# A change to a kernel

A Trainium2 kernel in raw Bass. Each change is traced through the code before it is run; then its result is given, and at the end why.

## The inputs

From the reference program:

~~~python
kernel_name = 'mk_decoder_postln_d1_seqx_r8_9555d8'
~~~

The reference program's inputs, by name, type and shape:

~~~text
x: float32 [4, 256, 256]
ctx_2048: float32 [4, 64, 256]
mask_BxS2_bk0: bool [4, 64]
L0_attn_Wq: float32 [256, 256]
L0_attn_Wk: float32 [256, 256]
L0_attn_Wv: float32 [256, 256]
L0_attn_Wo: float32 [256, 256]
L0_attn_gate: float32 [1, 16, 1, 1]
L0_xattn_norm_w: float32 [256]
L0_xattn_wq: float32 [256, 256]
L0_xattn_wk: float32 [256, 256]
L0_xattn_wv: float32 [256, 256]
L0_xattn_wo: float32 [256, 256]
L0_xattn_wg: float32 [256, 256]
L0_ffn_gate_w: float32 [64, 256]
L0_ffn_wg: float32 [64, 256, 96]
L0_ffn_wu: float32 [64, 256, 96]
L0_ffn_wd: float32 [64, 96, 256]
~~~

## The kernel

This version passes the check below. Parts that the changes do not touch are left out, as marked.

~~~python
from contextlib import ExitStack
import concourse.bass as bass
from concourse import mybir
import numpy as np
ALU = mybir.AluOpType
ACT = mybir.ActivationFunctionType
F32 = mybir.dt.float32
BF16 = mybir.dt.bfloat16
I32 = mybir.dt.int32
U8 = mybir.dt.uint8
AX = mybir.AxisListType
B, T, D = 4, 256, 256
P = 128
NT, NC = T // P, D // P
NH, HD = 16, 16
HC = NH // NC
HV = HD + 1
VW = 32
HG = P // VW
MEM = 64
E, TOPK, INNER, CAP = 64, 8, 96, 64
PAIRS = E // 2
RING = 8
LATE = 11
LATE_GRP = 4
GU_W, WD_W = 2 * 2 * NC * INNER, 2 * D
ROW = D + E + 1
NTOK = B * T
TILES = NTOK // P
ROWS = NTOK + CAP
SLOTS = E * CAP
GRING = 10
YRING = 6
CHAINS = 3
# ... lines 35 to 39 left out
W_NAMES = ("q", "k", "v", "o", "xq", "xg", "xo", "xk", "xv")
CONST = {}
# ... lines 42 to 45 left out
    CONST[_n] = slice(_at, _at + _w)
    _at += _w
CONST_W = _at
PARAM_W = NH + NC
def build(nc, x_tok, x_feat, weights, router, params, ctx_feat, mask_row, mask_col, consts,
          wgu, wd, out):
    with ExitStack() as ctx:
        def sb(name, shape, dt=F32):
            return ctx.enter_context(nc.sbuf_tensor(name, shape, dt))
# ... lines 55 to 66 left out
        w_sb = {n: carve([NC, D]) if n in ("q", "k", "v", "o") else sb(f"w_{n}", [P, NC, D]) for n in W_NAMES}
        router_sb = sb("router_sb", [P, NC, E])
        con = sb("con", [P, CONST_W])
# ... lines 70 to 74 left out
        cos, sin, ident = (con[:, CONST[n]] for n in ("cos", "sin", "ident"))
        xf = sb("xf", [P, NC, T])
        xt = sb("xt", [P, NT, D])
# ... lines 78 to 93 left out
        att_f = sb("att_f", [P, NH // HG, T])
# ... lines 95 to 98 left out
        res = sb("res", [P, NT, D])
        stats = sb("stats", [P, NT, 6])
        mv = sb("mv", [P, NT, 2])
        mhalf = sb("mhalf", [P, 8])
        nrm = sb("nrm", [P, 3, NT])
        rstd = nrm[:, 0]
        mean_of = sb("mean_of", [P, P])
        x1 = sb("x1", [P, NT, D])
        x1_f = sb("x1_f", [P, NC, T])
        xq_f = sb("xq_f", [P, NC, T])
# ... lines 109 to 112 left out
        mbias = sb("mbias", [1, B, HC, MEM], BF16)
        ones_row = sb("ones_row", [1, P], BF16)
        xk_f = sb("xk_f", [P, NC, B, MEM])
        xk_blk = sb("xk_blk", [P, NC, HC, MEM])
        xv_m = sb("xv_m", [P, B, NH, HD])
        xv_blk = sb("xv_blk", [P, B, NH // 2, 2, HD])
        xmax = sb("xmax", [P, NT, NH])
        xp = sb("xp", [P, NT, NH, MEM])
        xp_t = sb("xp_t", [P, NT, NH // 2, P])
        sgate = sb("sgate", [P, NT, D])
        rsum = sb("rsum", [P, NT, NH])
        rsum_w = sb("rsum_w", [P, NT, NH, HD])
        rsum_f = sb("rsum_f", [P, NC, T])
        xatt_f = sb("xatt_f", [P, NC, T])
        ygate = sb("ygate", [P, NT, D])
        row = sb("row", [P, NT, ROW])
        x2_f = sb("x2_f", [P, NC, T])
        lmax = sb("lmax", [P, NT])
        lbias = sb("lbias", [P, NT])
        eprob = sb("eprob", [P, NT, E])
        top = sb("top", [P, NT, TOPK])
        tsum = sb("tsum", [P, NT])
        left = sb("left", [P, NT, E])
        wrow = sb("wrow", [P, NT, E])
        keycol = sb("keycol", [P, NT])
        later = sb("later", [P, P], BF16)
        ones_sq = sb("ones_sq", [P, P], BF16)
        sel = sb("sel", [P, NT, E], BF16)
        sel_sum = sb("sel_sum", [P, NT, E], BF16)
        valid = sb("valid", [P, NT, E])
# ... lines 143 to 148 stand in the diff
        in_probs = flat.shape[1] // ROW
        gath_a = flat[:, 0:in_probs * ROW].rearrange("p (g r) -> p g r", g=in_probs)
        flat = xp[:].rearrange("p t h m -> p (t h m)")
        htanh, hgate, hid = (flat[:, i * 2 * INNER:(i + 1) * 2 * INNER].rearrange("p (g s) -> p g s", g=2)
# ... lines 153 to 181 left out
        frstd, fshift = flat[:, 8 * TILES:9 * TILES], flat[:, 9 * TILES:10 * TILES]
        fin_base = [32 * len(range(t, PAIRS - LATE, RING)) for t in range(TILES)]
        SA = ps("SA", [P, 1024])
        SB = ps("SB", [P, 1024])
# ... lines 186 to 195 stand in the diff
        PER = dict(
            xf_in=16, xt_in=16, qk_mm=1, v_mm=1, rot=2, rope=2, v_ev=1, high=1, rest_r=1, mid=1, low=1, parts_out=16,
            op_in=16 * (len(GROUPS_Q) + len(GROUPS_K)), fmin=1, fexp=1, feat=1, kfeat_mm=1, kfeat_ev=1,
            mem_mm=1, memory=1, lin_mm=1, s1_mm=GRP, s1_max=GRP, nmax_hi=1, nmax_lo=1, nmax_mm=1, nmax_rows=2, nmax_rows2=2,
            s2_mm=GRP, s2_exp=GRP, av_mm=GRP, att_ev=2, att_mm=1, r_lin=2, r_att=2, mix=2, mixed=1, mixed_mm=1, mixed_ev=1, o_mm=1,
            res1=1, stats=4, mv=4, var=4, rstd=2, x1=2, x1_mm=1, x1_ev=1,
            xq_mm=1, xq_ev=1, gate_mm=1, gate_th=2, kblk=2, x_mm=2, xmax=2, xsub=2, xexp=2,
            xpt_mm=2, xpt_ev=2, xav_mm=2, rsum=NT + 2, rsum_mm=1, rsum_ev=1, xatt=1, xo_mm=1, ygate=1, res2=1,
            x2=2, x2_mm=1, x2_ev=1, lg_mm=1, lmax=1, lbias=1, eprob=2, top=2, tsum=1,
            trec=1, left=2, wraw=1, wrow=2, sel=1, sel_sum=1, pos_mm=1, pval=3, eight=2, idx_slot=1, keycol=2,
            row_out=16, slotted=16 * NT * TOPK,
        )
        S = {n: ctx.enter_context(nc.semaphore(n)) for n in PER}
# ... lines 209 to 221 left out
            tensor=("x_mm", "s2_mm", "av_mm", "lin_mm"))
        BASE = {n: 1 for names in SEEDED.values() for n in names}
        def seed(eng, names):
            for n in names:
                eng.sem_inc(S[n], 1)
        def need(eng, name, b, k=None):
            eng.wait_ge(S[name], b * PER[name] + (PER[name] if k is None else k) + BASE.get(name, 0))
            if eng is nc.sync:
                passed(eng, "passed")
        def prev(eng, name, b):
            eng.wait_ge(S[name], b * PER[name] + BASE[name])
            if eng is nc.sync:
# ... lines 234 to 246 stand in the diff
            eng.dma_start(gu_p, wgu[p]).then_inc(sem, 16)
            eng.dma_start(wd_p, wd[p]).then_inc(sem, 16)
        block = ctx.enter_context(nc.Block())
        @block.sync
        def _(sp):
            seed(sp, SEEDED["sync"])
            sp.dma_start(xf[:], x_feat[0]).then_inc(S["xf_in"], 16)
            sp.dma_start(w_sb["k"][:], weights[1]).then_inc(S["wqk_in"], 16)
            sp.dma_start(con[:], consts).then_inc(S["consts"], 16)
            sp.dma_start(w_sb["v"][:], weights[2]).then_inc(S["wv_in"], 16)
# ... lines 257 to 261 left out
            def iteration(a, b, c):
# ... lines 263 to 265 left out
                if c is not None:
# ... lines 267 to 283 left out
                    if a is None:
                        sp.wait_ge(S["zeroed"], 2)
                        sp.dma_start(xin_d.rearrange("(p s) r -> s p r", s=P),
                                     zeros[:].unsqueeze(1).broadcast_to([P, PAIRS, ROW])).then_inc(S["zero_out"], 16)
                        for n in range(CHAINS):
                            sp.dma_start(acc_d[n].rearrange("(p r) d -> p r d", p=P),
                                         zeros[:, 0:D].unsqueeze(1).broadcast_to([P, 2 * ROWS // P, D])
                                         ).then_inc(S["zero_out"], 16)
# ... lines 292 to 307 stand in the diff
                sp.dma_start(gath(p), xin_d[p * P:(p + 1) * P]).then_inc(S["gath"][p % GRING], 16)
            need(sp, "slotted", B - 1)
            for p in range(GRING):
                load_rows(p)
            follows = {(p - LATE - RING if p - LATE - RING < RING else p - RING): p for p in range(RING + LATE, PAIRS)}
# ... lines 313 to 333 left out
        def _(pool):
# ... lines 335 to 347 left out
            def norm_scale(b, ln):
# ... lines 349 to 351 left out
                else:
# ... lines 353 to 355 left out
                    nc.gpsimd.tensor_scalar(nrm[:, 1], mv[:, :, 1], HD * (1.0 + 1e-6), HD * 1e-11, ALU.mult, ALU.add
                                            ).then_inc(S["var"], 1)
                    nc.gpsimd.tensor_scalar(nrm[:, 2], mv[:, :, 1], 4.0 * (1.0 + 1e-6), 4e-11, ALU.mult, ALU.add
                                            ).then_inc(S["var"], 1)
                nc.gpsimd.tensor_scalar(rstd, mv[:, :, 1], 1e-5, None, ALU.add).then_inc(S["var"], 1)
                need(pool, "var", b, 2 + ln)
                if ln == 1:
                    nc.gpsimd.tensor_tensor(nrm[:].rearrange("p k t -> p (k t)"), nrm[:].rearrange("p k t -> p (k t)"),
# ... lines 364 to 403 stand in the diff
                pool.wait_ge(S["yw"], p + 1)
                if p >= CHAINS:
                    pool.wait_ge(S["scat"][p % CHAINS], 16 * (p // CHAINS))
                nc.gpsimd.indirect_dma_start(acc_d[p % CHAINS], bass.IndirectOffsetOnAxis(ap=idx_out[:, p:p + 1], axis=0),
                                             yw[:, p % YRING, :], None, bounds_check=2 * ROWS - 1, oob_is_err=True,
                                             compute_op=ALU.add).then_inc(S["scat"][p % CHAINS], 16)
# ... lines 410 to 417 left out
        def _(act):
# ... lines 419 to 433 left out
            def iteration(a, b, c):
                def exp_group(g):
# ... lines 436 to 438 left out
                    nc.scalar.activation(probs[:, g % 2].rearrange("p a k t -> p (a k t)"), slot[g % 2][:], ACT.Exp,
                                         scale=HD ** -0.5).then_inc(S["s2_exp"], 1)
                def features_exp():
                    need(act, "fmin", c)
                    nc.scalar.activation(rot_a[:], rot_a[:], ACT.Exp).then_inc(S["fexp"], 1)
                def high_part():
                    need(act, "rope", c)
                    prev(act, "parts_out", c)
                    nc.scalar.activation(parts[:, :, 0], qk[:], ACT.Copy).then_inc(S["high"], 1)
                def middle_part():
                    need(act, "rest_r", c)
                    nc.scalar.activation(parts[:, :, 1], rest[:], ACT.Copy).then_inc(S["mid"], 1)
                def context_weights_exp(t):
                    need(act, "xsub", b, t + 1)
# ... lines 453 to 459 stand in the diff
                    nc.scalar.activation(rsum_f[:].rearrange("p c t -> p (c t)"), M[:, 1, :], ACT.Copy).then_inc(S["rsum_ev"], 1)
                def router_rows():
                    need(act, "x2_mm", b)
                    nc.scalar.activation(x2_f[:].rearrange("p c t -> p (c t)"), M[:, 0, :], ACT.Copy).then_inc(S["x2_ev"], 1)
                def router_exp():
                    need(act, "lbias", b)
                    need(act, "rstd", b)
                    for t in range(NT):
                        nc.scalar.activation(eprob[:, t], M[:, 1, t * E:(t + 1) * E], ACT.Exp,
                                             bias=lbias[:, t:t + 1], scale=nrm[:, 0, t:t + 1]).then_inc(S["eprob"], 1)
                if b is not None:
                    need(act, "x1_mm", b)
                    nc.scalar.activation(x1_f[:].rearrange("p c t -> p (c t)"), M[:, 0, :], ACT.Copy).then_inc(S["x1_ev"], 1)
                    need(act, "xq_mm", b)
                    nc.scalar.activation(xq_f[:].rearrange("p c t -> p (c t)"), M[:, 1, :], ACT.Copy).then_inc(S["xq_ev"], 1)
                    need(act, "gate_mm", b)
# ... lines 476 to 487 stand in the diff
                        nc.scalar.activation(q_op[SPLIT_ROWS:P, 4 * i:4 * i + 4],
                                             SB[0:32, 0:512].bitcast(BF16)[:, 0:T].unsqueeze(1).broadcast_to([32, 4, T]),
                                             ACT.Copy).then_inc(S["nmax_rows"], 1)
                    exp_group(0)
                    exp_group(1)
                    if b is not None:
                        context_weights_exp(1)
# ... lines 495 to 502 stand in the diff
                    exp_group(2)
                if c is not None:
                    features_exp()
# ... lines 506 to 532 left out
                if c is not None:
                    need(act, "kfeat_mm", c)
                    nc.scalar.activation(kfeat_tok[:].rearrange("p t d -> p (t d)"), O[:, 1, :], ACT.Copy).then_inc(S["kfeat_ev"], 1)
                if c is not None and a is None:
                    setup()
                if a is not None:
                    need(act, "mixed_mm", a)
                    nc.scalar.activation(mixed_f[:].rearrange("p c t -> p (c t)"), SB[:, 0:512], ACT.Copy).then_inc(S["mixed_ev"], 1)
                if b is not None:
# ... lines 542 to 548 stand in the diff
                    act.wait_ge(S["gu_mm"], p + 1)
                    if p >= 2:
                        act.wait_ge(S["hgate"], p - 1)
                    nc.scalar.activation(htanh[:, p % 2, :], M[:, p % 2, 0:INNER], ACT.Tanh, scale=0.5).then_inc(S["htanh"], 1)
                if 2 <= i <= PAIRS + 1:
# ... lines 554 to 557 left out
                    nc.scalar.activation(hid_f[:, p % 2, :], slot[p % 2][0:INNER, 512:512 + P], ACT.Copy).then_inc(S["hid_ev"], 1)
# ... lines 559 to 570 left out
        def _(dve):
# ... lines 572 to 612 left out
            def statistics(b, ln):
# ... lines 614 to 618 left out
                for t in range(NT):
                    nc.vector.bn_aggr(mv[:, t], stats[:, t]).then_inc(S["mv"], 1)
            def normalized(b, ln, dst, x_sem):
                need(dve, "mv", b, NT * ln)
                need(dve, "rstd", b, ln)
                for t in range(NT):
                    nc.vector.tensor_scalar(dst[:, t, 0:D], res[:, t], mv[:, t, 0:1], rstd[:, t:t + 1],
# ... lines 626 to 632 stand in the diff
                                        ALU.subtract).then_inc(S["xsub"], 1)
            def iteration(a, b, c):
                def score_max(g):
                    need(dve, "s1_mm", a, g + 1)
                    nc.vector.tensor_reduce(nmax[:, 2 * g:2 * g + 2, :].rearrange("p h t -> p (h t)"),
                                            slot[g % 2][:].rearrange("p (n k) -> p n k", k=T), AX.X, ALU.max,
                                            negate=True).then_inc(S["s1_max"], 1)
                def rotate():
                    need(dve, "qk_mm", c)
                    prev(dve, "feat", c)
                    src = O[:].rearrange("p a (c t) -> p (a c) t", c=NC)
# ... lines 644 to 677 left out
                def weight_sum(t):
                    need(dve, "xexp", b, t + 1)
                    nc.vector.tensor_reduce(rsum[:, t], xp[:, t], AX.X, ALU.add).then_inc(S["rsum"], 1)
                    if t == NT - 1:
                        need(dve, "rsum", b, NT)
                        nc.vector.reciprocal(rsum[:], rsum[:]).then_inc(S["rsum"], 1)
                        need(dve, "rsum", b, NT + 1)
                        nc.vector.tensor_copy(rsum_w[:], rsum[:].unsqueeze(3).broadcast_to([P, NT, NH, HD])).then_inc(S["rsum"], 1)
                def context_out():
                    need(dve, "xav_mm", b)
                    need(dve, "rsum_ev", b)
                    nc.vector.tensor_tensor(xatt_f[:].rearrange("p c t -> p (c t)"), M[:, 0, :],
                                            rsum_f[:].rearrange("p c t -> p (c t)"), ALU.mult).then_inc(S["xatt"], 1)
# ... lines 691 to 704 left out
                    nc.vector.tensor_copy(row[:, :, D + E], keycol[:]).then_inc(S["keycol"], 1)
                    normalized(b, 2, row, "x2")
                def router_max():
                    need(dve, "lg_mm", b)
                    nc.vector.tensor_reduce(lmax[:], M[:, 1, 0:NT * E].rearrange("p (t e) -> p t e", e=E), AX.X, ALU.max,
                                            negate=True).then_inc(S["lmax"], 1)
                    need(dve, "lmax", b)
                    need(dve, "rstd", b)
                    nc.vector.tensor_tensor(lbias[:], lmax[:], rstd, ALU.mult).then_inc(S["lbias"], 1)
# ... lines 714 to 719 left out
                    nc.vector.tensor_reduce(tsum[:], top[:], AX.X, ALU.add).then_inc(S["tsum"], 1)
# ... lines 721 to 725 left out
                    nc.vector.tensor_scalar(sel[:], left[:], 0.0, None, ALU.is_lt).then_inc(S["sel"], 1)
# ... lines 727 to 735 left out
                    nc.vector.tensor_scalar(keycol[:], keycol[:], 2.0 * T, None, ALU.add).then_inc(S["keycol"], 1)
                def slots():
                    need(dve, "pos_mm", b)
                    pos = M[:, 1, 256:256 + NT * E]
                    nc.vector.scalar_tensor_tensor(valid[:].rearrange("p t e -> p (t e)"), pos, float(CAP),
                                                   sel[:].rearrange("p t e -> p (t e)"), ALU.is_lt, ALU.mult
                                                   ).then_inc(S["pval"], 1)
                    nc.vector.scalar_tensor_tensor(place_val[:], pos.rearrange("p (t e) -> p t e", t=NT), -1.0,
                                                   con[:, CONST["base_slot"]].unsqueeze(1).broadcast_to([P, NT, E]),
                                                   ALU.mult, ALU.add).then_inc(S["pval"], 1)
                    need(dve, "pval", b, 2)
                    nc.vector.tensor_tensor(place_val[:], place_val[:], valid[:], ALU.mult).then_inc(S["pval"], 1)
                    need(dve, "pval", b)
                    for t in range(NT):
                        nc.vector.max(eight[:, t], place_val[:, t]).then_inc(S["eight"], 1)
                    need(dve, "eight", b)
                    nc.vector.tensor_scalar(idx_slot[:], eight[:], -1.0, float(SLOTS), ALU.mult, ALU.add).then_inc(S["idx_slot"], 1)
                    nc.vector.tensor_tensor(sel_sum[:], sel_sum[:], sel[:], ALU.add).then_inc(S["sel_sum"], 1)
# ... lines 754 to 810 left out
                if a is not None:
                    need(dve, "o_mm", a)
                    need(dve, "xt_in", a)
                    nc.vector.tensor_tensor(res[:].rearrange("p t d -> p (t d)"), SB[:, 512:1024],
                                            xt[:].rearrange("p t d -> p (t d)"), ALU.add).then_inc(S["res1"], 1)
                    statistics(a, 1)
                if b is not None:
                    slots()
                if c is not None:
# ... lines 820 to 826 stand in the diff
                    p = i
                    dve.wait_ge(S["gath"][p % GRING], 16 * (p // GRING + 1))
                    nc.vector.tensor_scalar(idx_out[:, p:p + 1], gath(p)[:, D + E:ROW], half, None, ALU.add
                                            ).then_inc(S["idx_out"], 1)
# ... lines 831 to 833 left out
                    nc.vector.tensor_copy(xin[:, p % 2].rearrange("p c s -> p (c s)"), O[:, p % 2, 0:D]).then_inc(S["xin"], 1)
# ... lines 835 to 879 left out
        def _(pe):
            seed(pe, SEEDED["tensor"])
            def mm(o, l, r, start=True, stop=True):
                return nc.tensor.matmul(o, l, r, start=start, stop=stop)
# ... lines 884 to 912 left out
            def project_tok(dst, wname, src):
                for t in range(NT):
                    for c in range(NC):
                        i = mm(dst[:, t * D:(t + 1) * D], src[:, c, t * P:(t + 1) * P], w_sb[wname][:, c], c == 0, c == NC - 1)
                return i
# ... lines 918 to 922 left out
            def iteration(a, b, c):
# ... lines 924 to 963 left out
                def weighted(g):
                    if g == 0:
                        need(pe, "mix", a, 1)
                        if c is not None:
                            need(pe, "rot", c)
                    need(pe, "s2_exp", a, g + 1)
                    for k in range(NT):
                        for i in range(2):
                            h = 2 * g + i
                            r, q = h % HG, h // HG
                            m = mm(O[r * VW:(r + 1) * VW, q // 2, (q % 2) * T:(q % 2 + 1) * T], vaug[:, k, h, :],
                                   probs[:, g % 2, i, k, :], k == 0, k == NT - 1)
                    m.then_inc(S["av_mm"], 1)
# ... lines 977 to 982 left out
                def queries():
                    need(pe, "xf_in", c)
                    if a is not None:
                        need(pe, "mix", a, 1)
                    if b is not None:
                        need(pe, "gate_th", b)
                    project(O[:, 0, :], "q", xf)
# ... lines 990 to 1014 left out
                def memory_read():
                    need(pe, "memory", c)
                    for t in range(NT):
                        for n in range(NC):
                            i = mm(O[:, t, n * HC * HV:(n + 1) * HC * HV], feat[:, 0, n, t * P:(t + 1) * P], memory[:, n])
                    i.then_inc(S["lin_mm"], 1)
                def context_scores(t):
# ... lines 1022 to 1040 stand in the diff
                    for j in range(NH // 2):
                        i = nc.tensor.transpose(dst[:, j // 4, (j % 4) * P:(j % 4 + 1) * P],
                                                xp[:, t, 2 * j:2 * j + 2, :].rearrange("p h m -> p (h m)"), ident)
                    i.then_inc(S["xpt_mm"], 1)
# ... lines 1045 to 1051 left out
                def weight_sums_turned():
                    need(pe, "rsum", b)
                    need(pe, "xpt_ev", b)
                    for t in range(NT):
                        for n in range(NC):
                            i = nc.tensor.transpose(M[:, 1, n * T + t * P:n * T + (t + 1) * P],
                                                    rsum_w[:, t, n * HC:(n + 1) * HC].rearrange("p h d -> p (h d)"), ident)
                    i.then_inc(S["rsum_mm"], 1)
                def context_out():
                    need(pe, "xatt", b)
                    need(pe, "rsum_ev", b)
                    project_tok(M[:, 1, :], "xo", xatt_f).then_inc(S["xo_mm"], 1)
# ... lines 1064 to 1066 left out
                def router_scores():
                    need(pe, "x2_ev", b)
                    for t in range(NT):
                        for n in range(NC):
                            i = mm(M[:, 1, t * E:(t + 1) * E], x2_f[:, n, t * P:(t + 1) * P], router_sb[:, n], n == 0, n == NC - 1)
                    i.then_inc(S["lg_mm"], 1)
                def slot_counts():
                    need(pe, "sel", b)
                    prev(pe, "sel_sum", b)
                    pe.wait_ge(S["k_rows"], 3)
                    for t in range(NT):
                        dst = M[:, 1, 256 + t * E:256 + (t + 1) * E]
                        mm(dst, later[:], sel[:, t], True, False)
                        if t == 1:
                            mm(dst, ones_sq[:], sel[:, 0], False, False)
                        mm(dst, ones_sq[:], sel_sum[:, 0], False, False)
                        i = mm(dst, ones_sq[:], sel_sum[:, 1], False, True)
                    i.then_inc(S["pos_mm"], 1)
# ... lines 1085 to 1109 left out
                if c is not None and b is None:
                    queries()
                if a is not None:
                    first(7)
# ... lines 1114 to 1122 stand in the diff
                    maxima_turned()
                if c is not None and b is not None:
                    queries()
                if a is not None:
# ... lines 1127 to 1169 left out
                if a is not None:
# ... lines 1171 to 1175 left out
                    project_tok(SB[:, 512:1024], "o", mixed_f).then_inc(S["o_mm"], 1)
# ... lines 1177 to 1179 left out
                    memory_products()
                if c is not None and a is None:
                    setup()
                if c is not None:
# ... lines 1184 to 1191 stand in the diff
                    if i >= 2:
                        pe.wait_ge(S["xin"], i - 1)
                    for c in range(NC):
                        m = nc.tensor.transpose(O[:, i % 2, c * P:(c + 1) * P], gath(i)[:, c * P:(c + 1) * P], ident)
# ... lines 1196 to 1227 left out
def lay_out(i):
# ... lines 1229 to 1247 left out
    con = np.zeros((P, CONST_W), f)
# ... lines 1249 to 1276 left out
~~~

## The check

Each version is built for the chip and then run in the instruction-level simulator with its race detector on. The run must end, and the outputs must be finite and agree with the reference within bounds. A version can fail by a data race, a semaphore race, a deadlock, NaN or inf, wrong values, a read of memory that it has not written, or a refusal by the build. The simulator fills memory that was never written with NaN and refuses most reads of bytes that still belong to an earlier tile. The race detector takes semaphore waits and drains, with what follows from them, as order. Queue order serves between TensorE's matmuls and transposes, except in the row-tile case below; on another engine it does not order a compute instruction's write after an earlier compute instruction's read, whatever the distance. It also counts as data races, when nothing orders them, two engines on one PSUM bank and 32-partition quadrant, reads included; two matmuls from different row tiles of one tiling mode into one bank and quadrant; and two Pool instructions in which different Q7 cores both read or both write the same 16 partitions, the cores being counted from each operand's start partition. A wait on an engine's compute instruction covers its earlier compute instructions. Most reads of SBUF or PSUM bytes last written under another tensor's name are refused, padding included.

## Change 1, to the kernel above

~~~diff
--- before.py
+++ after.py
@@ -143,6 +143,8 @@
         place_val = sb("place_val", [P, NT, E])
         eight = sb("eight", [P, NT, TOPK])
         idx_slot = sb("idx_slot", [P, NT, TOPK], I32)
+        idx_last = sb("idx_last", [P, NT, TOPK], I32)
+        row_last = att_f[:].rearrange("p g t -> p (g t)")[:, 0:NT * ROW].rearrange("p (t r) -> p t r", t=NT)
         idx_out = sb("idx_out", [P, PAIRS], I32)
         zeros = sb("zeros", [P, ROW])
         flat = probs[:].rearrange("p a b k t -> p (a b k t)")
@@ -186,10 +188,12 @@
         O = ps("O", [P, 2, 512])
         M = ps("M", [P, 2, 512])
         slot = (SA, SB)
-        def gate_place(a):
-            return O[:, 0, :] if a is not None else SA[:, 0:512]
-        def context_place(a, t):
-            return M if a is not None or t == 0 else O
+        def work_of(t):
+            return (M[:], SA[:].rearrange("p (a c) -> p a c", a=2))[t]
+        def scores_of(t):
+            return (O[:], SB[:].rearrange("p (a c) -> p a c", a=2))[t]
+        def by_feature(cols):
+            return cols.rearrange("p (c t) -> p c t", c=NC)
         part_d = nc.dram_tensor("part_d", [B, 2, 3, P, NC, T], BF16, kind="Internal").ap()
         xin_d = nc.dram_tensor("xin_d", [SLOTS, ROW], F32, kind="Internal").ap()
         acc_d = [nc.dram_tensor(f"acc_d{c}", [2 * ROWS, D], F32, kind="Internal").ap() for c in range(CHAINS)]
@@ -234,13 +238,13 @@
                 passed(eng, "passed")
         def passed(eng, which="passed"):
             eng.sem_inc(S[which], 1)
-        def pipelined(eng, iteration):
+        def pipelined(iteration, last_batch):
             iteration(None, None, 0)
             iteration(0, None, 1)
             for a in range(1, B - 1):
                 iteration(a, a - 1, a + 1)
             iteration(B - 1, B - 2, None)
-            iteration(None, B - 1, None)
+            last_batch(B - 1)
         def load_pair(eng, p):
             gu_p, wd_p = place(p)
             sem, _ = loaded(p)
@@ -292,16 +296,21 @@
                 if a is not None and b is None:
                     for p in range(RING):
                         load_pair(sp, p)
-                if b is not None and a is None:
-                    need(sp, "o_mm", b)
-                    for p in range(RING, RING + LATE):
-                        load_pair(sp, p)
-                if b is not None:
-                    need(sp, "x2", b)
-                    sp.wait_ge(S["zero_out"], 16 * (1 + CHAINS))
-                    sp.dma_start(acc_d[0][0:2 * NTOK].rearrange("(b t p h) d -> b h p t d", t=NT, p=P, h=2)[b, 0],
-                                 row[:, :, 0:D]).then_inc(S["row_out"], 16)
-            pipelined(sp, iteration)
+                if b is not None:
+                    rows_out(b, row)
+            def rows_out(b, rows):
+                need(sp, "x2", b)
+                sp.wait_ge(S["zero_out"], 16 * (1 + CHAINS))
+                sp.dma_start(acc_d[0][0:2 * NTOK].rearrange("(b t p h) d -> b h p t d", t=NT, p=P, h=2)[b, 0],
+                             rows[:, :, 0:D]).then_inc(S["row_out"], 16)
+            def last_batch(b):
+                need(sp, "res1", b)
+                sp.dma_start(xt[:], x_tok[b + 1]).then_inc(S["xt_in"], 16)
+                need(sp, "o_mm", b)
+                for p in range(RING, RING + LATE):
+                    load_pair(sp, p)
+                rows_out(b, row_last)
+            pipelined(iteration, last_batch)
             sp.wait_ge(S["xf_in"], 16 * (B + 1))
             sp.wait_ge(S["xt_in"], 16 * (B + 1))
             def load_rows(p):
@@ -364,40 +373,67 @@
                                             mhalf[:, 0:3 * NT], ALU.pow).then_inc(S["rstd"], 1)
                 else:
                     nc.gpsimd.tensor_tensor(rstd, rstd, mhalf[:, 0:NT], ALU.pow).then_inc(S["rstd"], 1)
-            def into_slots(b):
+            def context_keys(b):
+                prev(pool, "x_mm", b)
+                for n in range(NC):
+                    nc.gpsimd.tensor_tensor(
+                        xk_blk[:, n], xk_f[:, n, bass.ds(b, 1), :].broadcast_to([P, HC, MEM]),
+                        con[:, CONST["xhead_of_row"]].unsqueeze(2).broadcast_to([P, HC, MEM]), ALU.mult
+                    ).then_inc(S["kblk"], 1)
+            def into_slots(b, idx, rows, tiles, ranks=range(TOPK)):
+                for t in tiles:
+                    for k in ranks:
+                        nc.gpsimd.indirect_dma_start(
+                            xin_d, bass.IndirectOffsetOnAxis(ap=idx[:, t, k:k + 1], axis=0), rows[:, t, :], None,
+                            bounds_check=SLOTS - 1, oob_is_err=False).then_inc(S["slotted"], 16)
+            def rows_ready(b):
                 if b == 0:
                     pool.wait_ge(S["zero_out"], 16 * (1 + CHAINS))
                 need(pool, "idx_slot", b)
                 need(pool, "wrow", b)
                 need(pool, "x2", b)
                 need(pool, "keycol", b, 1)
-                for t in range(NT):
-                    for k in range(TOPK):
-                        nc.gpsimd.indirect_dma_start(
-                            xin_d, bass.IndirectOffsetOnAxis(ap=idx_slot[:, t, k:k + 1], axis=0), row[:, t, :], None,
-                            bounds_check=SLOTS - 1, oob_is_err=False).then_inc(S["slotted"], 16)
             def iteration(a, b, c):
                 if b is not None:
                     norm_scale(b, 1)
-                    pool.wait_ge(S["xk_ev"], 1)
-                    pool.wait_ge(S["consts"], 16)
-                    prev(pool, "x_mm", b)
-                    for n in range(NC):
-                        nc.gpsimd.tensor_tensor(
-                            xk_blk[:, n], xk_f[:, n, bass.ds(b, 1), :].broadcast_to([P, HC, MEM]),
-                            con[:, CONST["xhead_of_row"]].unsqueeze(2).broadcast_to([P, HC, MEM]), ALU.mult
-                        ).then_inc(S["kblk"], 1)
+                    if b == 0:
+                        pool.wait_ge(S["xk_ev"], 1)
+                        pool.wait_ge(S["consts"], 16)
+                        context_keys(b)
                     if b >= 1:
-                        into_slots(b - 1)
+                        rows_ready(b - 1)
+                        into_slots(b - 1, idx_slot, row, range(NT))
                 if c is not None:
                     need(pool, "high", c)
                     nc.gpsimd.tensor_tensor(rest[:], qk[:], parts[:, :, 0], ALU.subtract).then_inc(S["rest_r"], 1)
                     need(pool, "mid", c)
                     nc.gpsimd.tensor_tensor(parts[:, :, 2], rest[:], parts[:, :, 1], ALU.subtract).then_inc(S["low"], 1)
                 if b is not None:
+                    context_keys(b + 1)
                     norm_scale(b, 2)
-            pipelined(pool, iteration)
-            into_slots(B - 1)
+            def norm_scale_of(b, t):
+                need(pool, "mv", b, NT + t + 1)
+                if t == 0:
+                    need(pool, "x1", b)
+                nc.gpsimd.tensor_scalar(rstd[:, t:t + 1], mv[:, t, 1:2], 1e-5, None, ALU.add).then_inc(S["var"], 1)
+                need(pool, "var", b, 4 + t)
+                nc.gpsimd.tensor_tensor(rstd[:, t:t + 1], rstd[:, t:t + 1], mhalf[:, 0:1], ALU.pow).then_inc(S["rstd"], 1)
+            def last_batch(b):
+                norm_scale(b, 1)
+                rows_ready(b - 1)
+                into_slots(b - 1, idx_slot, row, (0,))
+                into_slots(b - 1, idx_slot, row, (1,), range(0, 3))
+                norm_scale_of(b, 0)
+                into_slots(b - 1, idx_slot, row, (1,), range(3, 5))
+                norm_scale_of(b, 1)
+                into_slots(b - 1, idx_slot, row, (1,), range(5, TOPK))
+                for t in range(NT):
+                    need(pool, "idx_slot", b, t + 1)
+                    need(pool, "wrow", b, t + 1)
+                    need(pool, "x2", b, t + 1)
+                    need(pool, "keycol", b, 1)
+                    into_slots(b, idx_last, row_last, (t,))
+            pipelined(iteration, last_batch)
             pool.wait_ge(S["row_out"], 16 * B + 1)
             def scatter(p):
                 pool.wait_ge(S["idx_out"], p + 1)
@@ -453,7 +489,7 @@
                     nc.scalar.activation(xp[:, t], xp[:, t], ACT.Exp, scale=nrm[:, 1, t:t + 1]).then_inc(S["xexp"], 1)
                 def context_turned(t):
                     need(act, "xpt_mm", b, t + 1)
-                    nc.scalar.activation(xp_t[:, t].rearrange("p j q -> p (j q)"), context_place(a, t)[:].rearrange("p a c -> p (a c)"),
+                    nc.scalar.activation(xp_t[:, t].rearrange("p j q -> p (j q)"), M[:].rearrange("p a c -> p (a c)"),
                                          ACT.Copy).then_inc(S["xpt_ev"], 1)
                 def weight_sums_moved():
                     need(act, "rsum_mm", b)
@@ -476,12 +512,9 @@
                     prev(act, "ygate", b)
                     need(act, "rstd", b, 1)
                     for t in range(NT):
-                        nc.scalar.activation(sgate[:, t], gate_place(a)[:, t * D:(t + 1) * D], ACT.Tanh, scale=nrm[:, 2, t:t + 1]
+                        nc.scalar.activation(sgate[:, t], O[:, 0, :][:, t * D:(t + 1) * D], ACT.Tanh, scale=nrm[:, 2, t:t + 1]
                                              ).then_inc(S["gate_th"], 1)
                     context_weights_exp(0)
-                    if a is None:
-                        context_weights_exp(1)
-                        context_turned(0)
                 if a is not None:
                     need(act, "nmax_mm", a)
                     for i in range(2):
@@ -495,8 +528,6 @@
                         context_turned(0)
                 if b is not None:
                     context_turned(1)
-                    if a is None:
-                        weight_sums_moved()
                 if c is not None:
                     high_part()
                 if a is not None:
@@ -542,7 +573,44 @@
                     router_exp()
                 if a is not None and c is not None:
                     values()
-            pipelined(act, iteration)
+            def last_batch(b):
+                def moved(ready, dst, src, sem, t):
+                    need(act, ready, b, t + 1)
+                    nc.scalar.activation(dst[:, :, t * P:(t + 1) * P], by_feature(src), ACT.Copy).then_inc(S[sem], 1)
+                def weights_exp(t):
+                    need(act, "xsub", b, t + 1)
+                    nc.scalar.activation(xp[:, t], xp[:, t], ACT.Exp, scale=nrm[:, 1, t:t + 1]).then_inc(S["xexp"], 1)
+                def gate_tanh(t):
+                    need(act, "gate_mm", b, t + 1)
+                    nc.scalar.activation(sgate[:, t], work_of(t)[:, 0, 0:D], ACT.Tanh, scale=nrm[:, 2, t:t + 1]
+                                         ).then_inc(S["gate_th"], 1)
+                def weights_moved(t):
+                    need(act, "xpt_mm", b, t + 1)
+                    nc.scalar.activation(xp_t[:, t].rearrange("p j q -> p (j q)"), scores_of(t).rearrange("p a c -> p (a c)"),
+                                         ACT.Copy).then_inc(S["xpt_ev"], 1)
+                def router_exp(t):
+                    need(act, "lbias", b, t + 1)
+                    nc.scalar.activation(eprob[:, t], scores_of(t)[:, 1, 0:E], ACT.Exp,
+                                         bias=lbias[:, t:t + 1], scale=nrm[:, 0, t:t + 1]).then_inc(S["eprob"], 1)
+                for t in range(NT):
+                    moved("x1_mm", x1_f, work_of(t)[:, 0, 0:D], "x1_ev", t)
+                for t in range(NT):
+                    moved("xq_mm", xq_f, work_of(t)[:, 1, 0:D], "xq_ev", t)
+                prev(act, "ygate", b)
+                need(act, "rstd", b, 1)
+                weights_exp(0)
+                gate_tanh(0)
+                weights_moved(0)
+                weights_exp(1)
+                gate_tanh(1)
+                moved("rsum_mm", rsum_f, work_of(0)[:, 1, D:2 * D], "rsum_ev", 0)
+                weights_moved(1)
+                moved("rsum_mm", rsum_f, work_of(1)[:, 1, D:2 * D], "rsum_ev", 1)
+                for t in range(NT):
+                    moved("x2_mm", x2_f, scores_of(t)[:, 0, 0:D], "x2_ev", t)
+                for t in range(NT):
+                    router_exp(t)
+            pipelined(iteration, last_batch)
             for i in range(PAIRS + 3):
                 if 1 <= i <= PAIRS:
                     p = i - 1
@@ -626,7 +694,7 @@
                                             ALU.subtract, ALU.mult).then_inc(S[x_sem], 1)
             def scores_less_max(a, b, t):
                 need(dve, "x_mm", b, t + 1)
-                sc = context_place(a, t)[:].rearrange("p a c -> p (a c)").rearrange("p (h m) -> p h m", m=MEM)
+                sc = M[:].rearrange("p a c -> p (a c)").rearrange("p (h m) -> p h m", m=MEM)
                 nc.vector.tensor_reduce(xmax[:, t], sc, AX.X, ALU.max).then_inc(S["xmax"], 1)
                 need(dve, "xmax", b, t + 1)
                 nc.vector.tensor_tensor(xp[:, t], sc, xmax[:, t].unsqueeze(2).broadcast_to([P, NH, MEM]),
@@ -820,7 +888,98 @@
                     memory_heads()
                 if b is None and a is None:
                     folded()
-            pipelined(dve, iteration)
+            def last_batch(b):
+                def less_max(t):
+                    need(dve, "x_mm", b, t + 1)
+                    sc = scores_of(t).rearrange("p a c -> p (a c)").rearrange("p (h m) -> p h m", m=MEM)
+                    nc.vector.tensor_reduce(xmax[:, t], sc, AX.X, ALU.max).then_inc(S["xmax"], 1)
+                    need(dve, "xmax", b, t + 1)
+                    nc.vector.tensor_tensor(xp[:, t], sc, xmax[:, t].unsqueeze(2).broadcast_to([P, NH, MEM]),
+                                            ALU.subtract).then_inc(S["xsub"], 1)
+                def weight_sum(t):
+                    need(dve, "xexp", b, t + 1)
+                    nc.vector.tensor_reduce(rsum[:, t], xp[:, t], AX.X, ALU.add).then_inc(S["rsum"], 1)
+                def weight_scale(t):
+                    need(dve, "rsum", b, 3 * t + 1)
+                    nc.vector.reciprocal(rsum[:, t], rsum[:, t]).then_inc(S["rsum"], 1)
+                    need(dve, "rsum", b, 3 * t + 2)
+                    nc.vector.tensor_copy(rsum_w[:, t], rsum[:, t].unsqueeze(2).broadcast_to([P, NH, HD])).then_inc(S["rsum"], 1)
+                def context_out(t):
+                    need(dve, "xav_mm", b, t + 1)
+                    need(dve, "rsum_ev", b, t + 1)
+                    nc.vector.tensor_tensor(xatt_f[:, :, t * P:(t + 1) * P], by_feature(work_of(t)[:, 1, 0:D]), rsum_f[:, :, t * P:(t + 1) * P],
+                                            ALU.mult).then_inc(S["xatt"], 1)
+                def residual(t):
+                    need(dve, "xo_mm", b, t + 1)
+                    nc.vector.scalar_tensor_tensor(ygate[:, t], sgate[:, t], 1.0, work_of(t)[:, 0, 0:D], ALU.add, ALU.mult
+                                                   ).then_inc(S["ygate"], 1)
+                    need(dve, "ygate", b, t + 1)
+                    nc.vector.scalar_tensor_tensor(res[:, t], ygate[:, t], 0.5, x1[:, t], ALU.mult, ALU.add).then_inc(S["res2"], 1)
+                def moments(t):
+                    need(dve, "res2", b, t + 1)
+                    nc.vector.bn_stats(stats[:, t], res[:, t]).then_inc(S["stats"], 1)
+                    need(dve, "stats", b, NT + t + 1)
+                    nc.vector.bn_aggr(mv[:, t], stats[:, t]).then_inc(S["mv"], 1)
+                def router_max(t):
+                    need(dve, "lg_mm", b, t + 1)
+                    nc.vector.tensor_reduce(lmax[:, t:t + 1], scores_of(t)[:, 1, 0:E], AX.X, ALU.max, negate=True
+                                            ).then_inc(S["lmax"], 1)
+                    need(dve, "lmax", b, t + 1)
+                    need(dve, "rstd", b, 2 + t)
+                    nc.vector.tensor_tensor(lbias[:, t:t + 1], lmax[:, t:t + 1], rstd[:, t:t + 1], ALU.mult).then_inc(S["lbias"], 1)
+                    need(dve, "mv", b, NT + t + 1)
+                    nc.vector.tensor_scalar(row_last[:, t, 0:D], res[:, t], mv[:, t, 0:1], rstd[:, t:t + 1],
+                                            ALU.subtract, ALU.mult).then_inc(S["x2"], 1)
+                def chosen(t):
+                    need(dve, "eprob", b, t + 1)
+                    nc.vector.max(top[:, t], eprob[:, t]).then_inc(S["top"], 1)
+                    need(dve, "top", b, t + 1)
+                    nc.vector.match_replace(left[:, t], top[:, t], eprob[:, t], -1.0).then_inc(S["left"], 1)
+                    nc.vector.tensor_reduce(tsum[:, t:t + 1], top[:, t], AX.X, ALU.add).then_inc(S["tsum"], 1)
+                    need(dve, "left", b, t + 1)
+                    nc.vector.tensor_scalar(sel[:, t], left[:, t], 0.0, None, ALU.is_lt).then_inc(S["sel"], 1)
+                    need(dve, "tsum", b, t + 1)
+                    nc.vector.reciprocal(tsum[:, t:t + 1], tsum[:, t:t + 1]).then_inc(S["trec"], 1)
+                    nc.vector.scalar_tensor_tensor(wrow[:, t], left[:, t], 0.0, eprob[:, t], ALU.is_lt, ALU.mult).then_inc(S["wraw"], 1)
+                    need(dve, "trec", b, t + 1)
+                    need(dve, "wraw", b, t + 1)
+                    nc.vector.tensor_scalar(row_last[:, t, D:D + E], wrow[:, t], tsum[:, t:t + 1], None, ALU.mult
+                                            ).then_inc(S["wrow"], 1)
+                def slots(t):
+                    need(dve, "pos_mm", b, t + 1)
+                    pos = work_of(t)[:, 1, 0:E]
+                    nc.vector.scalar_tensor_tensor(valid[:, t], pos, float(CAP), sel[:, t], ALU.is_lt, ALU.mult).then_inc(S["pval"], 1)
+                    nc.vector.scalar_tensor_tensor(place_val[:, t], pos, -1.0, con[:, CONST["base_slot"]], ALU.mult, ALU.add
+                                                   ).then_inc(S["pval"], 1)
+                    need(dve, "pval", b, 3 * t + 2)
+                    nc.vector.tensor_tensor(place_val[:, t], place_val[:, t], valid[:, t], ALU.mult).then_inc(S["pval"], 1)
+                    need(dve, "pval", b, 3 * t + 3)
+                    nc.vector.max(eight[:, t], place_val[:, t]).then_inc(S["eight"], 1)
+                    need(dve, "eight", b, t + 1)
+                    nc.vector.tensor_scalar(idx_last[:, t], eight[:, t], -1.0, float(SLOTS), ALU.mult, ALU.add).then_inc(S["idx_slot"], 1)
+                normalized(b, 1, x1, "x1")
+                dve.wait_ge(S["first_key"], 1)
+                need(dve, "keycol", b - 1)
+                nc.vector.tensor_copy(row_last[:, :, D + E], keycol[:]).then_inc(S["keycol"], 1)
+                less_max(0)
+                less_max(1)
+                weight_sum(0)
+                weight_scale(0)
+                weight_sum(1)
+                context_out(0)
+                weight_scale(1)
+                residual(0)
+                context_out(1)
+                moments(0)
+                residual(1)
+                moments(1)
+                router_max(0)
+                chosen(0)
+                router_max(1)
+                slots(0)
+                chosen(1)
+                slots(1)
+            pipelined(iteration, last_batch)
             half = con[:, CONST["half_of_row"]][:, 1:2]
             for i in range(PAIRS + 1):
                 if i < PAIRS:
@@ -1022,19 +1181,17 @@
                     need(pe, "kblk", b)
                     if t == 0:
                         need(pe, "xq_ev", b)
-                    elif a is not None:
+                    else:
                         need(pe, "xsub", b, t)
-                    dst = context_place(a, t)
+                    dst = M
                     for n in range(NC):
                         mm(dst[:, n, :], xq_f[:, n, t * P:(t + 1) * P], xk_blk[:, n], True, False)
                         i = mm(dst[:, n, :], ones_row[:], mbias[:, bass.ds(b, 1)].rearrange("o b h m -> o (b h m)"), False, True)
                     i.then_inc(S["x_mm"], 1)
                 def context_turned(t):
                     need(pe, "xexp", b, t + 1)
-                    dst = context_place(a, t)
-                    if a is None:
-                        need(pe, "xsub", b, t + 1)
-                    elif t == 0:
+                    dst = M
+                    if t == 0:
                         need(pe, "xsub", b)
                     else:
                         need(pe, "xpt_ev", b, t)
@@ -1114,9 +1271,7 @@
                 if b is not None:
                     if a is not None:
                         need(pe, "mix", a, 1)
-                    if a is None:
-                        context_scores(1)
-                    project_tok(gate_place(a), "xg", x1_f).then_inc(S["gate_mm"], 1)
+                    project_tok(O[:, 0, :], "xg", x1_f).then_inc(S["gate_mm"], 1)
                 if a is not None:
                     if b is not None:
                         context_scores(1)
@@ -1184,8 +1339,100 @@
                     memory_read()
                 if a is None and b is None:
                     folded()
+            def last_batch(b):
+                def turned(ready, dst, src, sem, t):
+                    need(pe, ready, b, t + 1)
+                    for n in range(NC):
+                        i = nc.tensor.transpose(dst[:, n * P:(n + 1) * P], src[:, t, n * P:(n + 1) * P], ident)
+                    i.then_inc(S[sem], 1)
+                def queries(t):
+                    need(pe, "x1_ev", b, t + 1)
+                    for o in range(NC):
+                        for n in range(NC):
+                            i = mm(work_of(t)[:, 1, o * P:(o + 1) * P], w_sb["xq"][:, n, o * P:(o + 1) * P], x1_f[:, n, t * P:(t + 1) * P],
+                                   n == 0, n == NC - 1)
+                    i.then_inc(S["xq_mm"], 1)
+                def scores(t):
+                    need(pe, "kblk", b)
+                    need(pe, "xq_ev", b, t + 1)
+                    dst = scores_of(t)
+                    for n in range(NC):
+                        mm(dst[:, n, :], xq_f[:, n, t * P:(t + 1) * P], xk_blk[:, n], True, False)
+                        i = mm(dst[:, n, :], ones_row[:], mbias[:, bass.ds(b, 1)].rearrange("o b h m -> o (b h m)"), False, True)
+                    i.then_inc(S["x_mm"], 1)
+                def tokens_projected(w, src, sem, t):
+                    for n in range(NC):
+                        i = mm(work_of(t)[:, 0, 0:D], src[:, n, t * P:(t + 1) * P], w_sb[w][:, n], n == 0, n == NC - 1)
+                    i.then_inc(S[sem], 1)
+                def weights_turned(t):
+                    need(pe, "xsub", b, t + 1)
+                    need(pe, "xexp", b, t + 1)
+                    dst = scores_of(t)
+                    for j in range(NH // 2):
+                        i = nc.tensor.transpose(dst[:, j // 4, (j % 4) * P:(j % 4 + 1) * P],
+                                                xp[:, t, 2 * j:2 * j + 2, :].rearrange("p h m -> p (h m)"), ident)
+                    i.then_inc(S["xpt_mm"], 1)
+                def weighted(t):
+                    need(pe, "xpt_ev", b, t + 1)
+                    for n in range(NC):
+                        for r in range(HG):
+                            j = n * HG + r
+                            i = mm(work_of(t)[r * VW:(r + 1) * VW, 1, n * P:(n + 1) * P],
+                                   xv_blk[:, bass.ds(b, 1), j].rearrange("p b e v -> p (b e v)"), xp_t[:, t, j, :])
+                    i.then_inc(S["xav_mm"], 1)
+                def weight_sums_turned(t):
+                    need(pe, "rsum", b, 3 * t + 3)
+                    for n in range(NC):
+                        i = nc.tensor.transpose(work_of(t)[:, 1, D + n * P:D + (n + 1) * P],
+                                                rsum_w[:, t, n * HC:(n + 1) * HC].rearrange("p h d -> p (h d)"), ident)
+                    i.then_inc(S["rsum_mm"], 1)
+                def context_out(t):
+                    need(pe, "gate_th", b, t + 1)
+                    need(pe, "xatt", b, t + 1)
+                    tokens_projected("xo", xatt_f, "xo_mm", t)
+                def router_scores(t):
+                    need(pe, "x2_ev", b, t + 1)
+                    for n in range(NC):
+                        i = mm(scores_of(t)[:, 1, 0:E], x2_f[:, n, t * P:(t + 1) * P], router_sb[:, n], n == 0, n == NC - 1)
+                    i.then_inc(S["lg_mm"], 1)
+                def slot_counts(t):
+                    need(pe, "sel", b, t + 1)
+                    dst = work_of(t)[:, 1, 0:E]
+                    mm(dst, later[:], sel[:, t], True, False)
+                    if t == 1:
+                        mm(dst, ones_sq[:], sel[:, 0], False, False)
+                    mm(dst, ones_sq[:], sel_sum[:, 0], False, False)
+                    mm(dst, ones_sq[:], sel_sum[:, 1], False, True).then_inc(S["pos_mm"], 1)
+                need(pe, "res1", b)
+                for t in range(NT):
+                    for n in range(NC):
+                        i = nc.tensor.transpose(work_of(t)[:, 0, n * P:(n + 1) * P], res[:, t, n * P:(n + 1) * P], ident)
+                    i.then_inc(S["x1_mm"], 1)
+                prev(pe, "eprob", b)
+                prev(pe, "pval", b)
+                queries(0)
+                queries(1)
+                scores(0)
+                scores(1)
+                tokens_projected("xg", x1_f, "gate_mm", 0)
+                weights_turned(0)
+                tokens_projected("xg", x1_f, "gate_mm", 1)
+                weighted(0)
+                weight_sums_turned(0)
+                weights_turned(1)
+                context_out(0)
+                weighted(1)
+                weight_sums_turned(1)
+                turned("res2", scores_of(0)[:, 0], res, "x2_mm", 0)
+                context_out(1)
+                router_scores(0)
+                turned("res2", scores_of(1)[:, 0], res, "x2_mm", 1)
+                router_scores(1)
+                prev(pe, "sel_sum", b)
+                slot_counts(0)
+                slot_counts(1)
             pe.wait_ge(S["wqk_in"], 32)
-            pipelined(pe, iteration)
+            pipelined(iteration, last_batch)
             for i in range(PAIRS + 3):
                 if i < PAIRS:
                     pe.wait_ge(S["gath"][i % GRING], 16 * (i // GRING + 1))
~~~

### Trace

1. The diff, in order.
 - SBUF: adds `idx_last` and `row_last`, a view of `att_f`. PSUM: `gate_place` and `context_place` give way to `work_of` (M, SA) and `scores_of` (O, SB). `pipelined` ends in `last_batch(B-1)`.
 - SP: `rows_out`; a `last_batch` that loads `xt` and the late pairs.
 - Pool: `context_keys` runs one batch ahead; `into_slots` is split; `norm_scale_of` works per tile.
 - ACT, DVE and PE: branches for `a is None` go; each gets a per-tile last batch.

2. Space and views. `idx_last` adds 2*8*4 = 64 bytes per partition. `att_f` holds 4*256 = 1024 floats and `row_last` takes 2*321 = 642, so it fits under one tensor name. Columns 0:256 come from the `x2` write, 256:320 from `wrow`, 320 from the `keycol` copy, so every byte is written before a row is sent.

3. Does the `row_last` write hit a late read of `att_f`? DVE writes it after `need(dve, "o_mm", a)` for batch 3. `o_mm` follows the attention matmuls on PE, and PE's `mixed_ev` wait stands behind ACT's copy. Those readers are finished. Whether hidden views in the expert phase use `att_f` is not printed; `load_rows` starts only after `need(sp, "slotted", B - 1)`.

4. SP. `x_tok[b + 1]` is x_tok[4] for b=3: out of bounds? The passing code waits `xt_in` for 16*(B+1) = 80, five loads, of which the fifth is this one; `xf_in` has the same count. The waits `res1`, `o_mm`, `x2` have their increments.

5. Pool keys. `context_keys(0)` runs at b=0, then `context_keys(b+1)` gives 1, 2, 3 at b=0, 1, 2. Each waits `prev(x_mm, b+1)`, i.e. 2(b+1)+1, so both score tiles of batch b are done before `xk_blk` changes. `kblk` reaches 8 for batch 3. The wait sits ahead of `norm_scale(b,2)`, but the scores of batch b do not need that norm, and the `low` part for c is issued before it. No cycle.

6. Pool norms, b=3. `norm_scale(3,1)` brings `var` to 12+3 and `rstd` to 6+1. `norm_scale_of(3,0)` waits `mv` at 12+3, adds `var` to 16 and waits for 16; tile 1 goes to 17 and waits for 17. `rstd` becomes 8, then 9, matching DVE's `need(rstd, b, 2 + t)`. Could rstd[:,t] be overwritten while `normalized` reads it? `need(pool, "x1", b)` closes this. The operands are [P,1] SBUF floats, legal for Pool.

7. PSUM on entry. M bank 0: PE waited `x2_ev` of batch 2 in `router_scores`. M bank 1: `prev(pe,"eprob",3)` and `prev(pe,"pval",3)` stand before `queries(0)`; `lmax` reads precede `eprob`. SA: the last exps are covered by `s2_exp` in `weighted`, and DVE's later reads come before `res1`. SB 0:512 is behind `mixed_ev`, SB 512:1024 behind `res1`. O: DVE's reads come before `res1`. `prev` indexes `BASE` directly, so both names must be seeded; those lines are left out, and the reuse of M from batch to batch in the old code calls for the same waits.

8. PSUM inside, tile 0. x1 transposes fill M0; `x1_ev` 1; queries fill M1 0:256; `xq_ev` 1; scores fill O; gate fills M0 after `x1_ev`. `weights_turned(0)` overwrites O after `xsub` 1, which covers both DVE reads. `weighted(0)` overwrites M1 after `xq_ev`; turned sums use M1 256:512. ACT reads that bank after `rsum_mm` 1, and DVE after `rsum_ev` 1, so the two do not collide. `context_out(0)` rewrites M0 after `gate_th` 1. The x2 transpose enters O0 and logits O1, both after `xpt_ev` 1. ACT's `router_exp` reads O1 behind `lbias`, hence behind DVE's max. `slot_counts(0)` writes M1 after `sel` 1, later than `xatt` 1. Tile 1 repeats this on SA and SB.

9. Accumulation bits. By the Trainium skill's PSUM page, `first_mm` clears the bank's bits for its quadrants, not data. Each group in `queries`, `scores` and `slot_counts` ends before the next start in that bank. `weighted` writes 32-partition outputs with full K, so it is column tiles, not row tiles.

10. Counters. `rsum`: sum 0 →1, reciprocal waits 1 →2, copy waits 2 →3; sum 1 →4, then waits 4 and 5, ending at 6. PE waits 3 and 6. `pval`: waits 2, 3, then 5, 6. Names with PER 1 (`trec`, `wraw`, `tsum`, `sel`, `xatt`, `lg_mm`, `idx_slot`) get two increments and are waited as 3+t+1, right for each tile. `stats` and `mv` start at 2 of batch 3 and go to 4. `keycol`: DVE waits 6, copy makes 7, Pool waits 7.

11. Deadlock order. PE stops at `weights_turned(0)` for `xexp` 1; ACT gives it after DVE's `less_max(0)`. `weighted(0)` gets `xpt_ev` 1. `weights_turned(1)` needs `xexp` 2, issued by ACT before `rsum_ev`. `context_out(0)` on DVE needs `rsum_ev` 1, available before `xpt_mm` 2. `weight_scale(1)` precedes `residual(0)`, so PE's `weight_sums_turned(1)` gets `rsum` 6 while DVE waits for `xo_mm` 1. PE's wait for `res2` 1 comes after `xo_mm` 1; `xatt` 2 follows from `rsum_ev` 2. ACT takes `x2_ev` 2 before `router_exp(0)`, and `res2` 2 comes before `router_max(0)`. All closes.

12. Same-engine write after read on DVE. `mv` is read by `normalized` and rewritten in `moments`: the `res2` self-wait covers it. `res` is rewritten after the `ygate` self-wait, and after `xo_mm` for PE's transposes. `xp` and `xmax` have PE's `x_mm`, behind `res1`. `lbias` of batch 2 is covered by an earlier DVE wait; `eprob`, which ACT rewrites, is covered by ACT's wait for `lbias`. `sgate` reaches DVE through PE's `gate_th` wait. `rsum_f` is rewritten behind `rsum_mm`, itself behind DVE's `rsum`.

13. Slot scatter. `idx_last` and `row_last` are separate from batch 2's buffers, so batch 2's transfers in flight are untouched. Scatter totals remain 16 per batch, 256 increments each, and SP waits for all. Batch 3 per tile waits `idx_slot`, `wrow`, `x2` and `keycol`.

14. Weighing: no fault was met. The riskiest access is the `row_last` write over `att_f`, closed by `need(dve, "o_mm", a)`; residual risk lies in the hidden seed list and hidden expert-phase waits. The forecast is a pass.

Verdict before the run: it passes the check (chance of passing: 80 in 100).

### Result

The version passed the check. It also gave the right result on a Trainium2 chip.

## Why change 1 passed

A near version failed with a data race:

~~~text
PsumBankConflict: PSUM bank conflict (core 0): Activation READ(M) and the earlier PE WRITE(M) both use PSUM bank 6, partitions 0-31, and nothing orders them: the earlier instruction is PE instruction #783 and engine Activation is only synchronized with PE instructions through #781.
Prior Instruction I-3685 :  PE Matmult out=[dt.float32@M_set+384:[[1024, 128], [1, 128]]] in=[dt.float32@con_set+512:[[869, 128], [1, 128]], dt.float32@res_set+384:[[512, 128], [1, 128]]] start_tensor_calc=True stop_tensor_calc=True is_transpose=True tile_size=(128, 128) tile_position=(0, 0)  update:S[x1_mm]++1
[cut]
~~~

From that version to this one (the hunks that bear on the fault; 12 others are left out):

~~~diff
--- before.py
+++ after.py
@@ -189,8 +189,10 @@
         M = ps("M", [P, 2, 512])
         slot = (SA, SB)
-        def tile_of(bank, t):
-            return bank.rearrange("p (c t) -> p c t", c=NC)[:, :, t * P:(t + 1) * P]
+        def work_of(t):
+            return (M[:], SA[:].rearrange("p (a c) -> p a c", a=2))[t]
         def scores_of(t):
-            return (O, SB[:].rearrange("p (a c) -> p a c", a=NC))[t]
+            return (O[:], SB[:].rearrange("p (a c) -> p a c", a=2))[t]
+        def by_feature(cols):
+            return cols.rearrange("p (c t) -> p c t", c=NC)
         part_d = nc.dram_tensor("part_d", [B, 2, 3, P, NC, T], BF16, kind="Internal").ap()
         xin_d = nc.dram_tensor("xin_d", [SLOTS, ROW], F32, kind="Internal").ap()
@@ -575,5 +577,5 @@
                 def moved(ready, dst, src, sem, t):
                     need(act, ready, b, t + 1)
-                    nc.scalar.activation(tile_of(dst[:].rearrange("p c t -> p (c t)"), t), tile_of(src, t), ACT.Copy).then_inc(S[sem], 1)
+                    nc.scalar.activation(dst[:, :, t * P:(t + 1) * P], by_feature(src), ACT.Copy).then_inc(S[sem], 1)
                 def weights_exp(t):
                     need(act, "xsub", b, t + 1)
@@ -581,18 +583,18 @@
                 def gate_tanh(t):
                     need(act, "gate_mm", b, t + 1)
-                    nc.scalar.activation(sgate[:, t], SA[:, t * D:(t + 1) * D], ACT.Tanh, scale=nrm[:, 2, t:t + 1]
+                    nc.scalar.activation(sgate[:, t], work_of(t)[:, 0, 0:D], ACT.Tanh, scale=nrm[:, 2, t:t + 1]
                                          ).then_inc(S["gate_th"], 1)
                 def weights_moved(t):
                     need(act, "xpt_mm", b, t + 1)
-                    nc.scalar.activation(xp_t[:, t].rearrange("p j q -> p (j q)"), scores_of(t)[:].rearrange("p a c -> p (a c)"),
+                    nc.scalar.activation(xp_t[:, t].rearrange("p j q -> p (j q)"), scores_of(t).rearrange("p a c -> p (a c)"),
                                          ACT.Copy).then_inc(S["xpt_ev"], 1)
                 def router_exp(t):
                     need(act, "lbias", b, t + 1)
-                    nc.scalar.activation(eprob[:, t], O[:, 0, t * E:(t + 1) * E], ACT.Exp,
+                    nc.scalar.activation(eprob[:, t], scores_of(t)[:, 1, 0:E], ACT.Exp,
                                          bias=lbias[:, t:t + 1], scale=nrm[:, 0, t:t + 1]).then_inc(S["eprob"], 1)
                 for t in range(NT):
-                    moved("x1_mm", x1_f, M[:, 0, :], "x1_ev", t)
+                    moved("x1_mm", x1_f, work_of(t)[:, 0, 0:D], "x1_ev", t)
                 for t in range(NT):
-                    moved("xq_mm", xq_f, M[:, 1, :], "xq_ev", t)
+                    moved("xq_mm", xq_f, work_of(t)[:, 1, 0:D], "xq_ev", t)
                 prev(act, "ygate", b)
                 need(act, "rstd", b, 1)
@@ -1404,5 +1407,5 @@
                 for t in range(NT):
                     for n in range(NC):
-                        i = nc.tensor.transpose(tile_of(M[:, 0, :], t)[:, n], res[:, t, n * P:(n + 1) * P], ident)
+                        i = nc.tensor.transpose(work_of(t)[:, 0, n * P:(n + 1) * P], res[:, t, n * P:(n + 1) * P], ident)
                     i.then_inc(S["x1_mm"], 1)
                 prev(pe, "eprob", b)
~~~

Tile-by-tile work could most easily have broken at the first overlap of the two tiles. PE transposes tile 0, adds to `x1_mm`, and goes straight on to tile 1. ACT waits only for `need(act, ready, b, t + 1)`, so its copy of tile 0 may run beside PE's tile-1 transposes.

In the near version both tiles used `M[:, 0, :]`. Tile 1 with n=1 started at column 128 + 256 = 384, the message's `M_set+384`, updating `x1_mm`. ACT was synchronized through #781, the write was #783, and both used bank 6. The message does not print the ACT instruction; it is likely the tile-0 `moved("x1_mm", ...)` copy. Disjoint columns did not help. The rule comes from the check's text and the PSUM skill page: two engines on one bank and quadrant must be ordered, reads included.

Here `work_of` returns M for tile 0 and SA for tile 1, so the tile-1 transposes leave M alone. Reuse within a tile has its own waits: `x1_ev` before the queries and gate, `gate_th` and `xatt` before the output projection, `rsum_ev` before DVE reads the bank that also holds the turned sums, and `sel` before the slot counts. `scores_of` splits O and SB likewise.

The trace in hindsight. The forecast was right. Step 8 decided it: it follows M and O through tile 0 and says "Tile 1 repeats this on SA and SB". It does not spell out the overlap that the near version shows, ACT copying tile 0 while PE transposes tile 1.

Step 3 and part of step 7 rested on the left-out `mixed_ev` wait on PE, step 7 also on the left-out seed list, and step 4 inferred the extent of `x_tok` from the wait for five loads. The passing check settles, for this version, the doubts over seeding, the fifth `xt` load and the expert phase's use of `att_f`.

To carry over. When a stage is split into tiles that signal separately, check that one engine's read of a finished tile and PE's write of the next use different PSUM banks (or quadrants), or have a wait between them; disjoint columns of one bank are not enough.
